# A change to a kernel

A Trainium2 kernel in Tile. Each change is traced through the code before it is run; then its result is given, and at the end why.

## The inputs

From the reference program:

~~~python
kernel_name = 'mk_seq_preln_d1_jaxref_r4_762ed8'
~~~

The reference program's inputs, by name, type and shape:

~~~text
L0_attn_x: float32 [8, 512, 256]
L0_attn_fWin: float32 [256, 1160]
L0_attn_fconvw: float32 [4, 1, 640]
L0_attn_fconvb: float32 [640]
L0_attn_fdtb: float32 [8]
L0_attn_fAlog: float32 [8]
L0_attn_fD: float32 [8]
L0_attn_fnormw: float32 [512]
L0_attn_fWout: float32 [512, 256]
L0_attn_bWin: float32 [256, 1160]
L0_attn_bconvw: float32 [4, 1, 640]
L0_attn_bconvb: float32 [640]
L0_attn_bdtb: float32 [8]
L0_attn_bAlog: float32 [8]
L0_attn_bD: float32 [8]
L0_attn_bnormw: float32 [512]
L0_attn_bWout: float32 [512, 256]
L0_attn_Wo: float32 [512, 256]
L0_attn_bo: float32 [256]
L0_ffn_W: float32 [256, 256]
L0_ffn_b: float32 [256]
L0_ffn_V_r: float32 [256, 32]
L0_ffn_C: float32 [256, 32]
~~~

## The kernel

This version passes the check below.

~~~python
from contextlib import ExitStack
import concourse.bass as bass
import concourse.tile as tile
from concourse import mybir
from concourse.masks import make_identity
from concourse._compat import with_exitstack
F32 = mybir.dt.float32
AF = mybir.ActivationFunctionType
ALU = mybir.AluOpType
PSUM = bass.MemoryType.PSUM
DRAM = bass.MemoryType.DRAM
P = 128
NB, L, DM = 8, 512, 256
NC = L // P
DI = 512
NS = 64
NH, HD = 8, 64
NK = DM // P
NBLK = DI // P
DPROJ = 2 * DI + 2 * NS + NH
XBC0, DT0 = DI, 2 * DI + 2 * NS
NSG = 2
R = 32
EPS = 1e-5
LOG1P_TERMS = 9
@with_exitstack
def tile_bimamba_ffn(
    ctx: ExitStack,
    tc: tile.TileContext,
    x: bass.AP,
    win: bass.AP,
    conv: bass.AP,
    heads: bass.AP,
    normw: bass.AP,
    wout_t: bass.AP,
    wo: bass.AP,
    bo: bass.AP,
    w_t: bass.AP,
    b_ffn: bass.AP,
    v_t: bass.AP,
    c_t: bass.AP,
    out: bass.AP,
):
    nc = tc.nc
    traced = nc.cur_bb.bb.instructions
    pinned = {"upto": len(traced)}
    def pin():
        for i in traced[pinned["upto"]:]:
            if i.engine in pinned:
                tc.add_manual_dep(
                    i, pinned[i.engine].name,
                    mybir.DependencyInfo(mybir.DependencyClass.NoSync, mybir.DependencyReason.DATA),
                    reason="order",
                )
            pinned[i.engine] = i
        pinned["upto"] = len(traced)
    pe, dve, act, pool, sp = nc.tensor, nc.vector, nc.scalar, nc.gpsimd, nc.sync
    const = ctx.enter_context(tc.tile_pool(name="const", bufs=1))
    dram = ctx.enter_context(tc.tile_pool(name="dram", bufs=2, space=DRAM))
    p_seed = ctx.enter_context(tc.tile_pool(name="p_seed", bufs=1, space=PSUM))
    p_proj = ctx.enter_context(tc.tile_pool(name="p_proj", bufs=3, space=PSUM))
    p_tr = ctx.enter_context(tc.tile_pool(name="p_tr", bufs=2, space=PSUM))
    p_y = ctx.enter_context(tc.tile_pool(name="p_y", bufs=2, space=PSUM))
    xin = ctx.enter_context(tc.tile_pool(name="xin", bufs=2))
    seqp = ctx.enter_context(tc.tile_pool(name="seq", bufs=2))
    small = ctx.enter_context(tc.tile_pool(name="small", bufs=2))
    convp = ctx.enter_context(tc.tile_pool(name="conv", bufs=2))
    chp = ctx.enter_context(tc.tile_pool(name="chunk", bufs=2))
    outp = ctx.enter_context(tc.tile_pool(name="outp", bufs=2))
    def ps(p, shape, name):
        return p.tile(shape, F32, name=name, tag=p.name)
    xt = {}
    def load(b, chunks=1):
        xt[b] = xin.tile([P, NC, DM], F32, name=f"x_{b}", tag="x")
        for c in range(0, NC, NC // chunks):
            cs = slice(c, c + NC // chunks)
            sp.dma_start(out=xt[b][:, cs], in_=x[b].rearrange("(c p) d -> p c d", p=P)[:, cs])
    win_sb = const.tile([P, 2, NK, DT0], F32, name="win_sb")
    wdt = const.tile([P, NK, 184], F32, name="wdt")
    conv_sb = const.tile([P, 2, NBLK + 1, 5], F32, name="conv_sb")
    normw_sb = const.tile([P, 2, NBLK], F32, name="normw_sb")
    bo_sb = const.tile([P, DM], F32, name="bo_sb")
    bf_sb = const.tile([P, DM], F32, name="bf_sb")
    dcol = const.tile([P, 2, NBLK], F32, name="dcol")
    dtb_col = const.tile([P, 1], F32, name="dtb_col")
    a_col = const.tile([P, 1], F32, name="a_col")
    def load_win(d, cols):
        sp.dma_start(out=win_sb[:, d, :, cols], in_=win[d].rearrange("(k p) n -> p k n", p=P)[:, :, cols])
    load(0, NC)
    for d in range(2):
        act.dma_start(out=conv_sb[:, d], in_=conv[d].rearrange("(k p) j -> p k j", p=P))
    load_win(0, slice(XBC0, DT0))
    load(1)
    load_win(1, slice(XBC0, DT0))
    pool.memset(wdt, 0.0)
    for d in range(2):
        act.dma_start(
            out=wdt[:, :, 56 + 64 * d:64 + 64 * d],
            in_=win[d].rearrange("(k p) n -> p k n", p=P)[:, :, DT0:DT0 + NH],
        )
        rows = slice(d * 64, (d + 1) * 64)
        for to, j in ((dtb_col, 0), (a_col, 1)):
            act.dma_start(
                out=to[rows, :], in_=heads[j, d].unsqueeze(0).unsqueeze(2).to_broadcast([NC * NSG, NH, 1])
            )
    for d in range(2):
        load_win(d, slice(0, XBC0))
    for d in range(2):
        sp.dma_start(out=normw_sb[:, d], in_=normw[d].rearrange("(k p) -> p k", p=P))
        for two in range(2):
            sp.dma_start(
                out=dcol[two * HD:(two + 1) * HD, d, :],
                in_=heads[2, d].rearrange("(k two) -> two k", two=2)[two:two + 1, :].to_broadcast([HD, NBLK]),
            )
    ident = const.tile([P, P], F32, name="ident")
    make_identity(nc, ident)
    seed = p_seed.tile([P, NC * P], F32, name="seed")
    ones = const.tile([P, 1], F32, name="ones")
    pool.memset(ones, 1.0)
    zeros = const.tile([P, P], F32, name="zeros")
    pool.memset(zeros, 0.0)
    neghalf = const.tile([P, NC], F32, name="neghalf")
    pool.memset(neghalf, -0.5)
    samed = const.tile([P, P], F32, name="samed")
    pool.memset(samed, 0.0)
    pool.memset(samed[:64, :64], 1.0)
    pool.memset(samed[64:, 64:], 1.0)
    fold = const.tile([P, 64], F32, name="fold")
    pool.tensor_tensor(fold, ident[:, :64], ident[:, 64:], ALU.add)
    cbd = []
    for i in range(2):
        cbd.append(const.tile([P, NC, 2, P], F32, name=f"cbd{i}"))
        pool.memset(cbd[i], 0.0)
    wy = const.tile([P, 2, NBLK, DM], F32, name="wy")
    wf = const.tile([P, NK, DM], F32, name="wf")
    staged = {}
    def load_weights():
        for d in range(2):
            wot = chp.tile([P, NK, DI], F32, name=f"wot{d}", tag="lam", bufs=6)
            sp.dma_start(out=wot, in_=wout_t[d].rearrange("(k p) n -> p k n", p=P))
            wo_sb = chp.tile([P, NK, DM], F32, name=f"wo_sb{d}", tag="yg", bufs=12)
            sp.dma_start(out=wo_sb, in_=wo[d * DM:(d + 1) * DM].rearrange("(k p) n -> p k n", p=P))
            staged[d] = wot, wo_sb
        wt_sb = chp.tile([P, NK, DM], F32, name="wt_sb", tag="yg", bufs=12)
        sp.dma_start(out=wt_sb, in_=w_t.rearrange("(k p) n -> p k n", p=P))
        vt_sb = outp.tile([R, DM], F32, name="vt_sb", tag="xh2")
        sp.dma_start(out=vt_sb, in_=v_t)
        ct_sb = outp.tile([R, DM], F32, name="ct_sb", tag="xh2")
        sp.dma_start(out=ct_sb, in_=c_t)
        staged["ffn"] = wt_sb, vt_sb, ct_sb
        sp.dma_start(out=bo_sb, in_=bo.to_broadcast([P, DM]))
        sp.dma_start(out=bf_sb, in_=b_ffn.to_broadcast([P, DM]))
    def prepare_wy(d):
        wot, wo_sb = staged[d]
        for blk in range(NBLK):
            pw = ps(p_y, [P, DM], f"pwy_{d}_{blk}")
            for k in range(NK):
                pe.matmul(
                    pw, lhsT=wot[:, k, blk * P:(blk + 1) * P], rhs=wo_sb[:, k, :],
                    start=(k == 0), stop=(k == NK - 1),
                )
            act.activation(wy[:, d, blk, :], pw, AF.Copy, scale=normw_sb[:, d, blk:blk + 1])
    def prepare_wf():
        wt_sb, vt_sb, ct_sb = staged["ffn"]
        for k in range(NK):
            pw = ps(p_y, [P, DM], f"pwf_{k}")
            pe.matmul(pw, lhsT=vt_sb[:, k * P:(k + 1) * P], rhs=ct_sb, start=True, stop=True)
            dve.tensor_tensor(wf[:, k, :], pw, wt_sb[:, k, :], ALU.add)
    def statistics(src, n, name, only=None, mv=None):
        if mv is None:
            mv = small.tile([P, n, 2], F32, name=f"{name}_mv", tag=f"mv{n}")
        for c in range(n) if only is None else only:
            st = small.tile([P, 6], F32, name=f"{name}_st{c}", tag="st", bufs=4)
            dve.bn_stats(st, src[:, c, :])
            dve.bn_aggr(mv[:, c, :], st)
        return mv
    def scales(mv, n, name):
        rs = small.tile([P, n], F32, name=f"{name}_rs", tag=f"lnrs{n}")
        nm = small.tile([P, n], F32, name=f"{name}_nm", tag=f"lnnm{n}")
        pool.tensor_scalar(rs, mv[:, :, 1], 1.0, EPS, ALU.mult, ALU.add)
        pool.tensor_tensor(rs, rs, neghalf[:, :n], ALU.pow)
        pool.tensor_tensor(nm, mv[:, :, 0], rs, ALU.mult)
        pool.tensor_scalar(nm, nm, -1.0, None, ALU.mult)
        return rs, nm
    seq = {b: {} for b in range(NB)}
    def stats1(b, c0):
        seq[b]["mv"] = statistics(xt[b], NC, f"ln1_{b}", range(c0, c0 + 2), seq[b].get("mv"))
    def scales1(b):
        seq[b]["rsnm"] = scales(seq[b].pop("mv"), NC, f"ln1_{b}")
    def norm1(b):
        rs, nm = seq[b].pop("rsnm")
        for c in range(NC):
            act.activation(
                xt[b][:, c, :], xt[b][:, c, :], AF.Identity, bias=nm[:, c:c + 1], scale=rs[:, c:c + 1]
            )
    def turn1(b, k):
        if k == 0:
            seq[b]["xhT"] = seqp.tile([P, NK, L], F32, name=f"xhT_{b}", tag="xhT", bufs=3)
        pt = ps(p_tr, [P, L], f"pxh_{b}_{k}")
        for c in range(NC):
            pe.transpose(pt[:, c * P:(c + 1) * P], xt[b][:, c, k * P:(k + 1) * P], ident)
        act.copy(seq[b]["xhT"][:, k, :], pt)
        if k == NK - 1:
            xt.pop(b)
    def sm(name, b0, shape=(P, P), bufs=1):
        return small.tile(list(shape), F32, name=f"{name}_{b0}", tag=name, bufs=bufs)
    F, W = slice(0, 64), slice(64, P)
    def steps_v(b0):
        pd = ps(p_tr, [P, P], f"pdt_{b0}")
        n = 0
        for i in range(NSG):
            for c in range(NC):
                w0 = 56 - (c * NSG + i) * NH
                for k in range(NK):
                    pe.matmul(
                        pd, lhsT=wdt[:, k, w0:w0 + P], rhs=seq[b0 + i]["xhT"][:, k, c * P:(c + 1) * P],
                        start=(n == 0), stop=(n == NSG * NC * NK - 1),
                    )
                    n += 1
        v = sm("v", b0)
        act.activation(v, pd, AF.Identity, bias=dtb_col[:, 0:1])
        return v
    class Steps:
        def __init__(self, b0, v):
            self.b0, self.v = b0, v
            self.r, self.dt, self.dec, self.wl = (sm(k, b0) for k in ("r", "dt", "dec", "wl"))
        def begin(m):
            pzu = ps(p_tr, [P, 2, P], f"pzu_{m.b0}")
            m.z, m.u = pzu[:, 0, :], pzu[:, 1, :]
            act.activation(m.u, m.v, AF.Abs)
            act.activation(m.u, m.u, AF.Exp, scale=-1.0)
        def ratio(m):
            dve.tensor_scalar(m.z, m.u, 2.0, None, ALU.add)
            dve.reciprocal(m.r, m.z)
            dve.tensor_tensor(m.z, m.u, m.r, ALU.mult)
            act.activation(m.u, m.z, AF.Square)
        def series(m):
            pol, u = m.r, m.u
            dve.tensor_scalar(pol, u, 1.0 / (2 * LOG1P_TERMS - 1), None, ALU.mult)
            for j in range(LOG1P_TERMS - 2, 0, -1):
                dve.scalar_tensor_tensor(pol, pol, 1.0 / (2 * j + 1), u, ALU.add, ALU.mult)
            dve.scalar_tensor_tensor(pol, pol, 1.0, m.z, ALU.add, ALU.mult)
            dve.tensor_scalar(u, m.v, 0.0, None, ALU.max)
            dve.scalar_tensor_tensor(m.dt, pol, 2.0, u, ALU.mult, ALU.add)
            dve.tensor_scalar(u, m.dt, a_col[:, 0:1], -1e30, ALU.mult, ALU.max)
            act.activation(u, u, AF.Exp)
            m.da = m.v
            act.copy(m.da, u)
        def decays(m):
            dec, wl, da, u = m.dec, m.wl, m.da, m.u
            dve.memset(wl[F, P - 1:P], 1.0)
            dve.memset(wl[W, 0:1], 1.0)
            dve.tensor_tensor_scan(wl[F, P - 2::-1], u[F, P - 1:0:-1], zeros[F, 1:], 1.0, ALU.mult, ALU.add)
            dve.tensor_tensor_scan(wl[W, 1:], u[W, :P - 1], zeros[W, 1:], 1.0, ALU.mult, ALU.add)
            dve.memset(da[F, 0:1], 0.0)
            dve.memset(da[W, P - 1:P], 0.0)
            dve.tensor_tensor_scan(dec[F], u[F], zeros[F], 1.0, ALU.mult, ALU.add)
            dve.tensor_tensor_scan(dec[W, ::-1], u[W, ::-1], zeros[W], 1.0, ALU.mult, ALU.add)
            g = {"rows": (m.dt, wl, dec)}
            g["dat"] = dram.tile([P, P], F32, name=f"dat_{m.b0}", tag="dat")
            g["dec"] = dram.tile([P, P], F32, name=f"dec_{m.b0}", tag="dec")
            sp.dma_start(out=g["dat"], in_=da)
            sp.dma_start(out=g["dec"], in_=dec)
            for i in range(NSG):
                seq[m.b0 + i]["g"], seq[m.b0 + i]["i"] = g, i
        def weigh(m):
            pool.tensor_tensor(m.wl, m.wl, m.dt, ALU.mult)
    def steps_by_token(b0):
        g = seq[b0]["g"]
        dt, wl, dec = g.pop("rows")
        pt = ps(p_tr, [P, 2, P], f"pdw_{b0}")
        pe.transpose(pt[:, 0, :], dt, ident)
        pe.transpose(pt[:, 1, :], wl, ident)
        g["dw"] = sm("dw", b0, (P, 2, P), bufs=2)
        act.copy(g["dw"], pt)
        last = sm("last", b0, (P, 64))
        act.activation(last[F], fold[F], AF.Copy, scale=dec[F, P - 1:P])
        act.activation(last[W], fold[W], AF.Copy, scale=dec[W, 0:1])
        pt = ps(p_tr, [P, NC, NSG * NH], f"ptot_{b0}")
        pe.matmul(pt.rearrange("p c j -> p (c j)"), lhsT=samed, rhs=last, start=True, stop=True)
        g["tot"] = sm("tot", b0, (P, NC, NSG * NH), bufs=2)
        act.copy(g["tot"][F], pt[F])
        act.copy(g["tot"][W], pt[W, ::-1, :])
    class Block:
        def __init__(self, b, d, blk):
            self.b, self.d, self.blk, self.s = b, d, blk, seq[b]
        def project(self):
            b, d, blk, s = self.b, self.d, self.blk, self.s
            if ("xc", d) not in s and blk < NBLK:
                s["xc", d] = seqp.tile([P, NBLK, L], F32, name=f"xc_{b}_{d}", tag="xc", bufs=4)
            c0 = XBC0 + blk * P
            pp = self.pp = ps(p_proj, [P, L], f"pp_{b}_{d}_{blk}")
            for k in range(NK):
                pe.matmul(
                    pp, lhsT=win_sb[:, d, k, c0:c0 + P], rhs=s["xhT"][:, k, :],
                    start=(k == 0), stop=(k == NK - 1),
                )
            if blk == NBLK:
                self.acc = convp.tile([P, L], F32, name=f"acc_{b}_{d}", tag="acc")
            else:
                self.acc = s["xc", d][:, blk, :]
            self.w = conv_sb[:, d, blk, :]
        def tap(self):
            act.activation(self.acc, self.pp, AF.Identity, bias=self.w[:, 4:5], scale=self.w[:, 3:4])
        def convolve(self):
            for j in range(1, 4):
                to, of = slice(j, L), slice(0, L - j)
                if self.d:
                    to, of = of, to
                dve.scalar_tensor_tensor(
                    self.acc[:, to], self.pp[:, of], self.w[:, 3 - j:4 - j], self.acc[:, to],
                    ALU.mult, ALU.add,
                )
        def silu(self):
            b, d, s = self.b, self.d, self.s
            if self.blk < NBLK:
                act.activation(self.acc, self.acc, AF.Silu)
                return
            if "bb" not in s:
                s["bb"] = seqp.tile([P, NC, P], F32, name=f"bb_{b}", tag="bb")
                s["cc"] = seqp.tile([P, NC, P], F32, name=f"cc_{b}", tag="cc")
            bs, cs = slice(0, NS), slice(NS, P)
            for to, rows in ((s["bb"], bs), (cbd[b % 2][:, :, d, :], cs), (s["cc"], cs)):
                half = to[d * NS:(d + 1) * NS]
                act.activation(
                    half if d == 0 else half[:, ::-1, :],
                    self.acc[rows, :].rearrange("p (c t) -> p c t", c=NC), AF.Silu,
                )
    def tokenwise_b(b):
        s = seq[b]
        pt = ps(p_tr, [P, NC, P], f"pbn_{b}")
        for c in range(NC - 1):
            pe.transpose(pt[:, c, :], s["bb"][:, c, :], ident)
        s["bn"] = seqp.tile([P, NC - 1, P], F32, name=f"bn_{b}", tag="bn")
        act.copy(s["bn"], pt[:, :NC - 1, :])
    def hb(ap):
        return ap.rearrange("p (h e) -> p h e", h=NH)
    class Pair:
        def __init__(self, b, c):
            self.b, self.c, self.s = b, c, seq[b]
            self.cn = (c, NC - 1 - c)
            self.tcol = [slice(n * P, (n + 1) * P) for n in self.cn]
            self.name = f"{b}_{c}"
            self.r0 = [d * 64 + (n * NSG + self.s["i"]) * NH for d, n in enumerate(self.cn)]
            self.xdt, self.xw = {}, {}
        def tile(self, tag, shape, bufs=2, d=""):
            return chp.tile(list(shape), F32, name=f"{tag}_{self.name}_{d}", tag=tag, bufs=bufs)
        def fetch(m):
            m.lam = [m.tile("lam", (P, NH, P), 6, d) for d in range(2)]
            for d in range(2):
                sp.dma_start(out=m.lam[d].rearrange("p h t -> p (h t)"), in_=m.spread("dat", d, P))
        def fetch_dec(m):
            if m.c:
                m.dec = m.tile("dec", (P, NH, P))
                for d in range(2):
                    sp.dma_start(
                        out=m.dec[d * NS:(d + 1) * NS].rearrange("p h t -> p (h t)"),
                        in_=m.spread("dec", d, NS),
                    )
        def spread(m, key, d, rows):
            of = m.s["g"][key][m.r0[d]:m.r0[d] + NH, :]
            return of.rearrange("h t -> (h t)").unsqueeze(0).to_broadcast([rows, NH * P])
        def scale_c(m):
            if m.c:
                pool.tensor_tensor(
                    m.dec, m.dec, m.s["cc"][:, m.c, :].unsqueeze(1).to_broadcast([P, NH, P]), ALU.mult
                )
        def scan(m, d):
            for a in range(2):
                lam = m.lam[d].rearrange("p (a h) t -> p a (h t)", a=2)[:, a, :]
                sd = seed
                if d:
                    lam, sd = lam[:, ::-1], seed[:, ::-1]
                dve.tensor_tensor_scan(lam, lam, sd, 0.0, ALU.mult, ALU.add)
        def turn(m, d):
            pt = ps(p_tr, [P, DI], f"pxs_{m.name}_{d}")
            for blk in range(NBLK):
                pe.transpose(pt[:, blk * P:(blk + 1) * P], m.s["xc", d][:, blk, m.tcol[d]], ident)
            m.xw[d] = m.tile("xs", (P, DI), 4, d)
            act.copy(m.xw[d], pt)
        def scale_x(m, d):
            dw = m.s["g"]["dw"]
            cols = slice(m.r0[d], m.r0[d] + NH)
            m.xdt[d] = m.tile("xdt", (P, DI), 4, d)
            for j, to in ((0, m.xdt[d]), (1, m.xw[d])):
                if j == 0 or m.c < NC - 1:
                    pool.tensor_tensor(
                        hb(to), hb(m.xw[d]), dw[:, j, cols].unsqueeze(2).to_broadcast([P, NH, HD]), ALU.mult
                    )
        def cb(m):
            m.pcb = ps(p_tr, [P, 2, P], f"cb_{m.name}")
            pe.matmul(
                m.pcb.rearrange("p d t -> p (d t)"), lhsT=m.s["bb"][:, m.c, :],
                rhs=cbd[m.b % 2][:, m.c].rearrange("p d t -> p (d t)"), start=True, stop=True,
            )
        def mix(m, d):
            dve.tensor_tensor(
                m.lam[d], m.lam[d], m.pcb[:, d, :].unsqueeze(1).to_broadcast([P, NH, P]), ALU.mult
            )
        def skip(m, d):
            yg = m.s["yg", d, m.cn[d]] = m.tile("yg", (P, NBLK, P), 12, d)
            for blk in range(NBLK):
                act.activation(
                    yg[:, blk, :], m.s["xc", d][:, blk, m.tcol[d]], AF.Copy, scale=dcol[:, d, blk:blk + 1]
                )
        def gate(m, d):
            if d == 0:
                m.sz = m.tile("sz", (P, 2, NBLK, P))
            pz = ps(p_proj, [P, NBLK, P], f"pz_{m.name}_{d}")
            for blk in range(NBLK):
                for k in range(NK):
                    pe.matmul(
                        pz[:, blk, :], lhsT=win_sb[:, d, k, blk * P:(blk + 1) * P],
                        rhs=m.s["xhT"][:, k, m.tcol[d]], start=(k == 0), stop=(k == NK - 1),
                    )
            m.pz = pz
        def gate_silu(m, d):
            act.activation(m.sz[:, d], m.pz, AF.Silu)
        def decay_state(m):
            if 0 < m.c < NC - 1:
                tot = m.s["g"]["tot"][:, m.c, m.s["i"] * NH:(m.s["i"] + 1) * NH]
                m.h_new = m.tile("h", (P, DI))
                pool.tensor_tensor(
                    hb(m.h_new), hb(m.s["h"]), tot.unsqueeze(2).to_broadcast([P, NH, HD]), ALU.mult
                )
        def outputs(m):
            m.py = [ps(p_y, [P, NBLK, P], f"py_{m.name}_{d}") for d in range(2)]
            def add(d, h, lhsT, rhs, first, last):
                blk, two = divmod(h, 2)
                pe.matmul(
                    m.py[d][two * HD:(two + 1) * HD, blk, :], lhsT=lhsT, rhs=rhs, start=first, stop=last,
                    skip_group_check=True,
                )
            order = [(d, 2 * blk + two) for blk in range(NBLK) for d in range(2) for two in range(2)]
            if m.c:
                for d, h in order:
                    rows = slice(d * NS, (d + 1) * NS)
                    add(d, h, m.s["h"][rows, h * HD:(h + 1) * HD], m.dec[rows, h, :], h < 2, False)
            for d in range(2):
                for h in range(NH):
                    add(d, h, m.xdt[d][:, h * HD:(h + 1) * HD], m.lam[d][:, h, :], m.c == 0 and h < 2, h >= NH - 2)
        def add_state(m):
            if m.c == NC - 1:
                return
            pst = ps(p_proj, [P, DI], f"pst_{m.name}")
            for d in range(2):
                rows = slice(d * NS, (d + 1) * NS)
                pe.matmul(pst[rows, :], lhsT=m.s["bn"][:, m.c, rows], rhs=m.xw[d], start=True, stop=True)
            if m.c == 0:
                m.h_new = m.tile("h", (P, DI))
                act.copy(m.h_new, pst)
            else:
                dve.tensor_tensor(m.h_new, m.h_new, pst, ALU.add)
            m.s["h"] = m.h_new
        def evict(m, d):
            yg = m.s["yg", d, m.cn[d]]
            dve.tensor_tensor(yg, m.py[d], yg, ALU.add)
        def times_gate(m, d):
            yg = m.s["yg", d, m.cn[d]]
            pool.tensor_tensor(yg, yg, m.sz[:, d], ALU.mult)
        def square(m, d):
            act.activation(m.sz[:, d], m.s["yg", d, m.cn[d]], AF.Square)
        def norm_sum(m):
            m.ss = ps(p_tr, [P, 2], f"ss_{m.name}")
            for d in range(2):
                pe.matmul(m.ss[:, d:d + 1], lhsT=m.sz[:, d, 0, :], rhs=ones, start=True, stop=True)
        def norm_mean(m):
            m.rs = small.tile([P, 2], F32, name=f"rms_{m.name}", tag="rms", bufs=8)
            dve.tensor_scalar(m.rs, m.ss, 1.0 / DI, EPS, ALU.mult, ALU.add)
        def norm_power(m):
            pool.tensor_tensor(m.rs, m.rs, neghalf[:, :2], ALU.pow)
            for d in range(2):
                m.s["rs", d, m.cn[d]] = m.rs[:, d:d + 1]
        def presum(m):
            sq = m.sz
            pool.tensor_tensor(sq[:, :, :2], sq[:, :, :2], sq[:, :, 2:], ALU.add)
            pool.tensor_tensor(sq[:, :, 0], sq[:, :, 0], sq[:, :, 1], ALU.add)
    class Tail:
        def __init__(self, b, c):
            self.b, self.c, self.s, self.name = b, c, seq[b], f"{b}_{c}"
            self.rows = slice(c * P, (c + 1) * P)
        def load(t):
            t.x1 = outp.tile([P, 1, DM], F32, name=f"x1_{t.name}", tag="x1", bufs=4)
            sp.dma_start(out=t.x1[:, 0, :], in_=x[t.b, t.rows, :])
        def bias1(t):
            pool.tensor_tensor(t.x1[:, 0, :], t.x1[:, 0, :], bo_sb, ALU.add)
        def project(t):
            t.pm = ps(p_proj if t.b == NB - 1 else p_y, [P, 2, DM], f"pm_{t.name}")
            for d in range(2):
                yg = t.s.pop(("yg", d, t.c))
                for blk in range(NBLK):
                    pe.matmul(
                        t.pm[:, d, :], lhsT=yg[:, blk, :], rhs=wy[:, d, blk, :],
                        start=(blk == 0), stop=(blk == NBLK - 1),
                    )
        def residual(t):
            for d in range(2):
                dve.scalar_tensor_tensor(
                    t.x1[:, 0, :], t.pm[:, d, :], t.s["rs", d, t.c], t.x1[:, 0, :], ALU.mult, ALU.add
                )
            t.mv = statistics(t.x1, 1, f"ln2_{t.name}")
        def scales(t):
            t.rs, t.nm = scales(t.mv, 1, f"ln2_{t.name}")
        def norm2(t):
            t.xh = outp.tile([P, DM], F32, name=f"xh2_{t.name}", tag="xh2")
            act.activation(t.xh, t.x1[:, 0, :], AF.Identity, bias=t.nm, scale=t.rs)
        def bias2(t):
            pool.tensor_tensor(t.x1[:, 0, :], t.x1[:, 0, :], bf_sb, ALU.add)
        def turn(t):
            pt = ps(p_tr, [P, NK, P], f"pxt_{t.name}")
            for k in range(NK):
                pe.transpose(pt[:, k, :], t.xh[:, k * P:(k + 1) * P], ident)
            t.xT = outp.tile([P, NK, P], F32, name=f"xT_{t.name}", tag="xT")
            act.copy(t.xT, pt)
        def ffn(t):
            t.pf = ps(p_y, [P, DM], f"pf_{t.name}")
            for k in range(NK):
                pe.matmul(t.pf, lhsT=t.xT[:, k, :], rhs=wf[:, k, :], start=(k == 0), stop=(k == NK - 1))
        def add_ffn(t):
            dve.tensor_tensor(t.x1[:, 0, :], t.pf, t.x1[:, 0, :], ALU.add)
        def store(t):
            sp.dma_start(out=out[t.b, t.rows, :], in_=t.x1[:, 0, :])
    blocks = [(d, blk) for blk in [NBLK, *range(NBLK)] for d in range(2)]
    first = {key: Block(0, *key) for key in blocks}
    xh = xt[0]
    halves = []
    for c0 in range(0, NC, 2):
        mv = statistics(xh[:, c0:c0 + 2], 2, f"ln1_0_{c0}")
        halves.append(scales(mv, 2, f"ln1_0_{c0}"))
    for half, (rs, nm) in enumerate(halves):
        c = 2 * half
        act.activation(xh[:, c, :], xh[:, c, :], AF.Identity, bias=nm[:, 0:1], scale=rs[:, 0:1])
        c += 1
        dve.tensor_scalar(xh[:, c, :], xh[:, c, :], rs[:, 1:2], nm[:, 1:2], ALU.mult, ALU.add)
    seq[0]["xhT"] = seqp.tile([P, NK, L], F32, name="xhT_0", tag="xhT", bufs=3)
    pt = [ps(p_tr, [P, L], f"pxh_0_{k}") for k in range(NK)]
    for c in range(NC):
        for k in range(NK):
            pe.transpose(pt[k][:, c * P:(c + 1) * P], xh[:, c, k * P:(k + 1) * P], ident)
    act.copy(seq[0]["xhT"][:, 0, :], pt[0])
    dve.tensor_copy(seq[0]["xhT"][:, 1, :], pt[1])
    xt.pop(0)
    for j in range(NC):
        dve.tensor_copy(seed[:, j * P:(j + 1) * P], ident)
    def projected(*key):
        first[key].project()
        first[key].tap()
    projected(0, NBLK)
    projected(0, 0)
    projected(0, 1)
    stats1(1, 0)
    first[0, NBLK].convolve()
    stats1(1, 2)
    scales1(1)
    norm1(1)
    for k in range(NK):
        turn1(1, k)
    first[0, NBLK].silu()
    v = steps_v(0)
    st = Steps(0, v)
    st.begin()
    act.activation(a_col, a_col, AF.Exp)
    first[0, 0].convolve()
    dve.tensor_scalar(a_col, a_col, -1.0, None, ALU.mult)
    st.ratio()
    first[0, 0].silu()
    projected(1, NBLK)
    first[0, 1].convolve()
    st.series()
    first[0, 1].silu()
    projected(1, 0)
    first[1, NBLK].convolve()
    st.decays()
    st.weigh()
    first[1, NBLK].silu()
    projected(1, 1)
    load_weights()
    first[1, 0].convolve()
    tokenwise_b(0)
    steps_by_token(0)
    first[1, 0].silu()
    projected(0, 2)
    first[1, 1].convolve()
    first[1, 1].silu()
    load(2)
    order = [(b, c) for b in range(NB) for c in range(NC)]
    n = len(order)
    pairs = {i: Pair(*order[i]) for i in range(2)}
    for i in range(2):
        pairs[i].fetch()
        pairs[i].fetch_dec()
    q = pairs[0]
    projected(1, 2)
    first[0, 2].convolve()
    first[0, 2].silu()
    projected(0, 3)
    first[1, 2].convolve()
    first[1, 2].silu()
    projected(1, 3)
    q.scan(0)
    first[0, 3].convolve()
    first[0, 3].silu()
    q.turn(0)
    q.scale_x(0)
    first[1, 3].convolve()
    q.skip(0)
    first[1, 3].silu()
    q.gate(0)
    q.gate_silu(0)
    q.turn(1)
    q.scale_x(1)
    q.gate(1)
    q.gate_silu(1)
    q.cb()
    q.skip(1)
    q.mix(0)
    q.scan(1)
    q.mix(1)
    prepare_wy(0)
    prepare_wy(1)
    prepare_wf()
    pin()
    todo = {}
    for b in range(1, NB):
        if b == 1:
            share = ((0, 0, 4), (0, 1, 3), (0, 2, 3))
        elif b % NSG:
            share = ((b - 2, 3, 3), (b - 1, 0, 3), (b - 1, 1, 2), (b - 1, 2, 2))
        else:
            share = ((b - 2, 3, 3), (b - 1, 0, 1), (b - 1, 1, 3), (b - 1, 2, 3))
        k = 0
        for bb, c, m in share:
            todo[bb, c] = [Block(b, *blocks[k + j]) for j in range(m)]
            k += m
    ends = [(b, c) for b in range(NB) for c in (1, 2, 0, 3)]
    begin = [min(j + NC - 1, n - 1 + (j % NC) // 2) if j >= n - NC else j + NC - 1 for j in range(n)]
    tails = {}
    def when(t, *what):
        for one in t if isinstance(t, list) else [t]:
            if one is not None:
                for w in what:
                    getattr(one, w)()
    def begun(at):
        return [tails[j] for j in range(n) if begin[j] == at]
    st = late = before = None
    for i in range(n + 2):
        p, q = pairs.get(i), pairs.get(i + 1)
        b, c = order[i] if i < n else (NB, 0)
        t, t0 = begun(i), begun(i - 1)
        work = todo.get((b, c), [])
        work = work + [None] * (4 - len(work))
        even = b % NSG == 0
        ahead = b + 2 if even else b + 1
        if i + 2 < n:
            pairs[i + 2] = Pair(*order[i + 2])
            pairs[i + 2].fetch()
        if even and c == 0 and b + 3 < NB:
            load(b + 3)
        if not even and c == 1 and b + 3 < NB:
            load(b + 3)
        when(t0, "scales", "norm2", "bias2")
        when(before, "norm_power")
        if p:
            p.decay_state()
        when(late, "silu")
        if p:
            p.outputs()
            for d in range(2):
                p.evict(d)
                p.times_gate(d)
            p.add_state()
        if q:
            for d in range(2):
                q.turn(d)
        when(work[0], "project")
        if p:
            for d in range(2):
                p.square(d)
        when(work[0], "tap")
        when(t0, "turn")
        if q:
            q.cb()
            q.gate(0)
            q.gate_silu(0)
            for d in range(2):
                q.scale_x(d)
        if st and c == 0:
            st.begin()
            st.ratio()
        if q:
            for d in range(2):
                q.scan(d)
            q.skip(0)
        when(work[0], "convolve", "silu")
        if q:
            q.mix(0)
            q.mix(1)
        if st and c == 0:
            st.series()
            st.decays()
            st.weigh()
        when(t0, "ffn", "add_ffn")
        when(t, "bias1")
        if p:
            p.presum()
        if q:
            q.scale_c()
        when(t, "project", "residual")
        if even and 1 <= c <= 2 and ahead + 1 < NB:
            stats1(ahead + 1, 2 * c - 2)
        if even and c == 0 and ahead < NB:
            stats1(ahead, 2)
            if b == 0:
                stats1(ahead, 0)
            scales1(ahead)
        if not even and c == 3 and b + 3 < NB:
            stats1(b + 3, 0)
        if even and c == 2 and ahead + 1 < NB:
            scales1(ahead + 1)
        when(work[1], "project", "tap")
        if q:
            q.skip(1)
        when(work[1], "convolve")
        if q:
            q.gate(1)
            q.gate_silu(1)
        when(work[1], "silu")
        if p:
            p.norm_sum()
            p.norm_mean()
        if c == 0 and b + 1 < NB:
            tokenwise_b(b + 1)
        for w in work[2:]:
            when(w, "project", "tap", "convolve")
        if b == 0:
            when(work[3], "silu")
        late, before = work[2], p
        if i + 2 < n:
            pairs[i + 2].fetch_dec()
        when(t0, "store")
        for j in range(n):
            if begin[j] == i + 1:
                tails[j] = Tail(*ends[j])
                tails[j].load()
        if even and c in (1, 3) and ahead < NB:
            one = ahead + (c == 3)
            norm1(one)
            turn1(one, 0)
            turn1(one, 1)
            if c == 3:
                st = Steps(ahead, steps_v(ahead))
        if not even and c == 1 and st:
            steps_by_token(ahead)
            st = None
        pairs.pop(i, None)
        pin()
def kernel(**inputs):
    import numpy as np
    import concourse.bacc as bacc
    from concourse.bass_utils import run_bass_kernel_spmd
    g = {k: np.asarray(v) for k, v in inputs.items()}
    def both(name):
        return [g[f"L0_attn_f{name}"], g[f"L0_attn_b{name}"]]
    arrays = {
        "x": g["L0_attn_x"],
        "win": np.stack(both("Win")),
        "conv": np.stack(
            [np.concatenate([w[:, 0, :].T, b[:, None]], axis=1) for w, b in zip(both("convw"), both("convb"))]
        ),
        "heads": np.stack([np.stack(both(n)) for n in ("dtb", "Alog", "D")]),
        "normw": np.stack(both("normw")),
        "wout_t": np.stack([w.T for w in both("Wout")]),
        "wo": g["L0_attn_Wo"],
        "bo": g["L0_attn_bo"][None, :],
        "w_t": g["L0_ffn_W"].T,
        "b_ffn": g["L0_ffn_b"][None, :],
        "v_t": g["L0_ffn_V_r"].T,
        "c_t": g["L0_ffn_C"].T,
    }
    arrays = {f"in_{k}_dram": np.ascontiguousarray(v) for k, v in arrays.items()}
    nc = bacc.Bacc("TRN2", target_bir_lowering=False, num_devices=1)
    args = [
        nc.dram_tensor(k, v.shape, mybir.dt.from_np(v.dtype), kind="ExternalInput").ap()
        for k, v in arrays.items()
    ]
    args.append(nc.dram_tensor("out_0_dram", (NB, L, DM), F32, kind="ExternalOutput").ap())
    with tile.TileContext(nc) as tc:
        tile_bimamba_ffn(tc, *args)
    r = run_bass_kernel_spmd(nc, [arrays], core_ids=[0])
    return r.results[0]["out_0_dram"]
~~~

## The check

Each version is built for the chip and then run in the instruction-level simulator with its race detector on. The run must end, and the outputs must be finite and agree with the reference within bounds. A version can fail by a data race, a semaphore race, a deadlock, NaN or inf, wrong values, a read of memory that it has not written, or a refusal by the build. The simulator fills memory that was never written with NaN and refuses most reads of bytes that still belong to an earlier tile. Tile gives a tile its slot at its first write; tiles of one tag take their slots in the order in which the code first writes them, while other ready work may be reordered; a deadlock over slots is found when the kernel is built. The race detector takes semaphore waits and drains, with what follows from them, as order. Queue order serves between TensorE's matmuls and transposes, except in the row-tile case below; on another engine it does not order a compute instruction's write after an earlier compute instruction's read, whatever the distance. It also counts as data races, when nothing orders them, two engines on one PSUM bank and 32-partition quadrant, reads included; two matmuls from different row tiles of one tiling mode into one bank and quadrant; and two Pool instructions in which different Q7 cores both read or both write the same 16 partitions, the cores being counted from each operand's start partition. A wait on an engine's compute instruction covers its earlier compute instructions. Most reads of SBUF or PSUM bytes last written under another tensor's name are refused, padding included.

## Change 1, to the kernel above

~~~diff
--- before.py
+++ after.py
@@ -217,22 +217,21 @@
                         start=(n == 0), stop=(n == NSG * NC * NK - 1),
                     )
                     n += 1
-        v = sm("v", b0)
+        v, e = sm("v", b0), sm("dec", b0)
         act.activation(v, pd, AF.Identity, bias=dtb_col[:, 0:1])
-        return v
+        act.activation(e, v, AF.Abs)
+        act.activation(e, e, AF.Exp, scale=-1.0)
+        return v, e
     class Steps:
-        def __init__(self, b0, v):
-            self.b0, self.v = b0, v
-            self.r, self.dt, self.dec, self.wl = (sm(k, b0) for k in ("r", "dt", "dec", "wl"))
-        def begin(m):
+        def __init__(self, b0, v, e):
+            self.b0, self.v, self.dec = b0, v, e
+            self.r, self.dt, self.wl = (sm(k, b0) for k in ("r", "dt", "wl"))
+        def ratio(m):
             pzu = ps(p_tr, [P, 2, P], f"pzu_{m.b0}")
             m.z, m.u = pzu[:, 0, :], pzu[:, 1, :]
-            act.activation(m.u, m.v, AF.Abs)
-            act.activation(m.u, m.u, AF.Exp, scale=-1.0)
-        def ratio(m):
-            dve.tensor_scalar(m.z, m.u, 2.0, None, ALU.add)
+            dve.tensor_scalar(m.z, m.dec, 2.0, None, ALU.add)
             dve.reciprocal(m.r, m.z)
-            dve.tensor_tensor(m.z, m.u, m.r, ALU.mult)
+            dve.tensor_tensor(m.z, m.dec, m.r, ALU.mult)
             act.activation(m.u, m.z, AF.Square)
         def series(m):
             pol, u = m.r, m.u
@@ -556,9 +555,7 @@
     for k in range(NK):
         turn1(1, k)
     first[0, NBLK].silu()
-    v = steps_v(0)
-    st = Steps(0, v)
-    st.begin()
+    st = Steps(0, *steps_v(0))
     act.activation(a_col, a_col, AF.Exp)
     first[0, 0].convolve()
     dve.tensor_scalar(a_col, a_col, -1.0, None, ALU.mult)
@@ -643,9 +640,9 @@
     def begun(at):
         return [tails[j] for j in range(n) if begin[j] == at]
     st = late = before = None
-    for i in range(n + 2):
-        p, q = pairs.get(i), pairs.get(i + 1)
-        b, c = order[i] if i < n else (NB, 0)
+    for i in range(n):
+        p, q = pairs[i], pairs.get(i + 1)
+        b, c = order[i]
         t, t0 = begun(i), begun(i - 1)
         work = todo.get((b, c), [])
         work = work + [None] * (4 - len(work))
@@ -654,58 +651,57 @@
         if i + 2 < n:
             pairs[i + 2] = Pair(*order[i + 2])
             pairs[i + 2].fetch()
-        if even and c == 0 and b + 3 < NB:
-            load(b + 3)
-        if not even and c == 1 and b + 3 < NB:
+        if (c == 0 if even else c == 1) and b + 3 < NB:
             load(b + 3)
         when(t0, "scales", "norm2", "bias2")
         when(before, "norm_power")
-        if p:
-            p.decay_state()
+        p.decay_state()
         when(late, "silu")
-        if p:
-            p.outputs()
-            for d in range(2):
-                p.evict(d)
-                p.times_gate(d)
-            p.add_state()
+        p.outputs()
+        for d in range(2):
+            p.evict(d)
+            p.times_gate(d)
+        p.add_state()
         if q:
             for d in range(2):
                 q.turn(d)
         when(work[0], "project")
-        if p:
-            for d in range(2):
-                p.square(d)
+        for d in range(2):
+            p.square(d)
         when(work[0], "tap")
         when(t0, "turn")
+        if even and c in (1, 3) and ahead < NB:
+            turn1(ahead + (c == 3), 0)
+            turn1(ahead + (c == 3), 1)
         if q:
             q.cb()
             q.gate(0)
             q.gate_silu(0)
             for d in range(2):
                 q.scale_x(d)
+            q.scan(0)
         if st and c == 0:
-            st.begin()
             st.ratio()
         if q:
-            for d in range(2):
-                q.scan(d)
+            q.scan(1)
             q.skip(0)
-        when(work[0], "convolve", "silu")
+        if not (st and c == 0):
+            when(work[0], "convolve", "silu")
         if q:
             q.mix(0)
             q.mix(1)
+        when(t0, "ffn", "add_ffn")
         if st and c == 0:
             st.series()
-            st.decays()
-            st.weigh()
-        when(t0, "ffn", "add_ffn")
         when(t, "bias1")
-        if p:
-            p.presum()
+        p.presum()
         if q:
             q.scale_c()
         when(t, "project", "residual")
+        if st and c == 0:
+            st.decays()
+            st.weigh()
+            when(work[0], "convolve", "silu")
         if even and 1 <= c <= 2 and ahead + 1 < NB:
             stats1(ahead + 1, 2 * c - 2)
         if even and c == 0 and ahead < NB:
@@ -725,10 +721,11 @@
             q.gate(1)
             q.gate_silu(1)
         when(work[1], "silu")
-        if p:
-            p.norm_sum()
-            p.norm_mean()
-        if c == 0 and b + 1 < NB:
+        p.norm_sum()
+        p.norm_mean()
+        if even and c in (0, 2) and ahead < NB:
+            norm1(ahead + (c == 2))
+        if c == 2 and b + 1 < NB:
             tokenwise_b(b + 1)
         for w in work[2:]:
             when(w, "project", "tap", "convolve")
@@ -742,18 +739,25 @@
             if begin[j] == i + 1:
                 tails[j] = Tail(*ends[j])
                 tails[j].load()
-        if even and c in (1, 3) and ahead < NB:
-            one = ahead + (c == 3)
-            norm1(one)
-            turn1(one, 0)
-            turn1(one, 1)
-            if c == 3:
-                st = Steps(ahead, steps_v(ahead))
+        if even and c == 3 and ahead < NB:
+            st = Steps(ahead, *steps_v(ahead))
         if not even and c == 1 and st:
             steps_by_token(ahead)
             st = None
-        pairs.pop(i, None)
+        pairs.pop(i)
         pin()
+    t, t0 = begun(n), begun(n - 1)
+    when(before, "norm_power")
+    when(t0, "scales", "norm2", "bias2")
+    when(t, "bias1")
+    when(t[:1], "project")
+    when(t0, "turn")
+    when(t[1:], "project")
+    when(t[:1], "residual", "scales", "norm2", "bias2")
+    when(t0, "ffn", "add_ffn", "store")
+    when(t[1:], "residual", "scales", "norm2", "bias2")
+    when(t, "turn", "ffn", "add_ffn", "store")
+    pin()
 def kernel(**inputs):
     import numpy as np
     import concourse.bacc as bacc
~~~

### Trace

1. Hunks, in order.
 - `steps_v`: adds `e = sm("dec", b0)`, written by ACT (Abs, then Exp); returns `v, e`. Tag "dec", bufs=1.
 - `Steps`: takes `dec` from outside; `begin` is gone. `ratio` now creates `pzu` (p_tr) and reads `m.dec` in place of `m.u`.
 - Preamble: `st = Steps(0, *steps_v(0))`, no `begin`.
 - Loop head: `range(n)`, `pairs[i]`, load condition merged.
 - Body: `turn1` moves from the iteration's end to after the tail's turn; `scan(0)` goes before `ratio`; `ffn` goes before `series`; `decays`, `weigh` and, in that case, work[0]'s convolve/silu go after the tail's residual.
 - `norm1` moves to c 0 and 2; `tokenwise_b` moves from c==0 to c==2.
 - End: `steps_v` stays at even c==3; the last two iterations become an explicit epilogue.

2. Names. The only `begin()` calls were in the preamble and in `if st and c == 0`; both are removed. The list `begin` is separate. `series` and `decays` read `m.r, m.u, m.z, m.dt, m.wl, m.dec, m.v`: r, dt, wl, dec and v come from `__init__`, z and u from `ratio`, which is called first in both places. Every name is bound before use.

3. Is `dec` written before `ratio` reads it? `act.activation(e, v, AF.Abs)` writes all 128x128, then Exp in place. `ratio` computes z = dec+2, r = 1/z, z = dec*r, u = z squared. Algebraically and in fp32 storage this is the former u/(u+2). The product has two SBUF inputs, both from partition 0, and a 4-byte PSUM output; no instruction has two PSUM tensor inputs. The Trainium skill's PSUM page allows fp32 VectorE writes. Legal, same values.

4. Can the earlier write of tag "dec" (one slot) wait on a later reader? dec_0's readers are `ratio`, the DMA in `decays`, and `last` in `steps_by_token(0)`, all in the preamble. dec_2 is first written at (0,3). Its readers end at (1,1) with `steps_by_token(2)`; dec_4 starts at (2,3), dec_6 at (4,3). Each first write follows the old tile's last reader. Within one tile, the DVE scans in `decays` overwrite bytes that DVE read in `ratio`; Tile tracks this WAR from access history and emits the waits. The two scans cover `dec[F]` and `dec[W]`, so no stale exponent remains.

5. p_tr has two banks. At (1,0): turn(0), turn(1) are copied out, tail turn is copied out, then `cb` takes one bank and `pzu` the other. pcb is read until `mix(1)`, pzu until the scans in `decays`. Does any p_tr tile begin between them? skip, ffn (p_y), bias1, presum, scale_c, tail project (p_y, as t.b is 0, 2 or 4 here and never 7) and residual take none. The next is `ss`, in pcb's bank, after mix. In the preamble pd is read into v, pzu starts in `ratio`, and only p_proj tiles appear before `decays`; `tokenwise_b(0)` follows. It closes.

6. p_proj has three banks. At odd b, c=0 the order is pst (read in `add_state`), work[0].pp, pz of gate(0), then convolve, then pz of gate(1). The even-b share `(b - 1, 0, 1)` gives one block, so work[1] is None. At most two are live before convolve. Deferred block index 3 is key (1,0), an xc block of b+1, whose first reader is `turn` at (b,3). No bb/cbd write is deferred.

7. `pin()` chains each engine in traced order, so a slot deadlock needs a first write traced before the old tile's last access. xhT, bufs=3: xhT_2 at (0,1) takes the free slot. xhT_3 at (0,3), now mid-iteration, takes xhT_0's slot. Last reader of xhT_0: gate(0)/gate(1) for pair (0,3), at i=2. In i=3 q is (1,0). xhT_4 at (2,1) replaces xhT_1, last read at i=6; xhT_5 at (2,3) replaces xhT_2, last read at i=10. Last trip: xhT_7 at (4,3) replaces xhT_4, last read at (4,2). Closed.

8. Does `norm1` have its statistics? (0,0): stats1(2,2), stats1(2,0), scales1(2), then norm1(2). (0,1): turn1(2), later stats1(3,0). (0,2): stats1(3,2), scales1(3), norm1(3). (0,3): turn1(3), then steps_v(2), which reads xhT_2 and xhT_3. For ahead=4, `stats1(4,0)` is at (1,3) and the rest at (2,0). At b=6 ahead is 8 and all is skipped. x slots: x_4 is loaded at (1,1) after turn1(2) at (0,1); x_5 at (2,0) after turn1(3) at (0,3); x_7 at (4,0) after turn1(5) at (2,3). The merged load condition is equal to the old pair.

9. `tokenwise_b(b+1)` at (b,2). bb_1 is written by work[0], work[1] at (0,0); bb_2 at (0,3), read at (1,2). Would bb_2 overtake a reader in its slot? It takes bb_0's, last read by `cb` for pair (0,3) at i=2. bb_3 at (1,3) takes bb_1's, whose readers tokenwise at (0,2) and cb at i=6 precede. bn_{b+1} is first read in `add_state` at (b+1,0), two iterations later; it replaces bn_{b-1}, last read at (b-1,2). Closed.

10. Epilogue. n=32, and `begin` for j=27..31 is 30,31,31,32,32. At i=31 `begin[j] == i + 1` creates tails 30 and 31, so t=[30,31] = chunks 0 and 3 of b=7, t0=[28,29]. x1, bufs=4: 30 and 31 take the slots of 26 and 27; 27 is stored as t0 at i=31, before that load.
 - `before` is pair 31: `norm_power` finishes its rs before any residual. `("yg", 1, 0)` and `("yg", 0, 3)` come from pair 31, gated in i=31.
 - xh2, bufs=2: xh_28 and xh_29 are written by t0 norm2 and read by t0 turn; xh_30's norm2 follows that turn, xh_31 too.
 - mv1, bufs=2: mv_28 and mv_29 are read by t0 scales before residual of 30.
 - xT, bufs=2: xT_28/29 are read by t0 ffn before t turn.
 - p_proj holds pm_30 and pm_31, two of three; p_y's pf tiles are each consumed by add_ffn at once.
 - Does each tail run every method once? t0: scales, norm2, bias2, turn, ffn, add_ffn, store. t: bias1, project, residual, scales, norm2, bias2, turn, ffn, add_ffn, store. The four last stores happen. `late` after i=31 is work[2] of (7,3), None, so no silu is lost.

11. Loop bounds: `pairs[i]` exists for 0 and 1 from the preamble and for 2..31 from `pairs[i + 2]`. At i=31 `pairs.get(32)` is None, and q uses are guarded.

12. Races. Moved Pool instructions (scales, bias1, bias2, norm_power, weigh) all start at partition 0 over 128 partitions, so the same Q7 cores meet the same partitions. In pzu, DVE and ACT share a bank; the dependency tracker serializes same-bank pairs of two engines within a tensor. The row-tiled matmuls of `outputs` keep their order, and p_y tiles still begin in the same sequence, each released by its evict.

13. Space: no tag, shape or bufs grew; "dec" already existed with the same shape.

14. Weighing: no fault was met. The riskiest new access is the early ACT write into the single "dec" slot; `steps_by_token(ahead)` at odd c==1, before the next `steps_v` at even c==3, closes it. The second is pzu held across the tail's work, closed by the absence of any p_tr tile before `decays`. The forecast is a pass.

Verdict before the run: it passes the check (chance of passing: 93 in 100).

### Result

The version passed the check.

## Why change 1 passed

A near version deadlocked:

~~~text
DeadlockException: Deadlock detected!
Tile xh2_7_3_6345 (needed by I-6346, InstActivation from kernel.py::505) is waiting for a slot of tag 'xh2' of pool 'outp' (bufs=2); all of that tag's slots are held by xh2_7_0_6320, xh2_7_2_6295.
If the tiles on a line above must be live at the same time, raise bufs= for their tag or give some of them another tag.
  line 788, in kernel: with tile.TileContext(nc) as tc:
~~~

From that version to this one:

~~~diff
--- before.py
+++ after.py
@@ -749,10 +749,13 @@
     t, t0 = begun(n), begun(n - 1)
     when(before, "norm_power")
-    for one in t0:
-        when(one, "scales", "norm2", "bias2")
-    for one in t:
-        when(one, "bias1", "project", "residual", "scales", "norm2", "bias2")
-    for one in t0 + t:
-        when(one, "turn", "ffn", "add_ffn", "store")
+    when(t0, "scales", "norm2", "bias2")
+    when(t, "bias1")
+    when(t[:1], "project")
+    when(t0, "turn")
+    when(t[1:], "project")
+    when(t[:1], "residual", "scales", "norm2", "bias2")
+    when(t0, "ffn", "add_ffn", "store")
+    when(t[1:], "residual", "scales", "norm2", "bias2")
+    when(t, "turn", "ffn", "add_ffn", "store")
     pin()
 def kernel(**inputs):
~~~

The riskiest place is the epilogue. Tag `xh2` has two slots, yet four tails pass through: `t0` (7_1, 7_2) and `t` (7_0, 7_3). `when(t0, "turn")` now precedes both `norm2` calls of `t`, so the transposes that free the two slots are traced first.

In the near version, `when(one, "bias1", "project", "residual", "scales", "norm2", "bias2")` ran for all of `t` before any turn. The message says xh2_7_3 waits while xh2_7_0 and xh2_7_2 hold the slots, so xh2_7_1 had already been released. The rest of the cycle is read from the code, since the message does not name it:
- `for one in t0 + t` put 7_1's `ffn` on PE before 7_2's turn.
- That `ffn` needs `act.copy(t.xT, pt)`, which `pin()` holds behind 7_3's `norm2` on ACT.
- 7_3's `norm2` waits for the slot that only 7_2's turn frees.

Here both turns of `t0` stand before any `ffn`, and their `xT` copies stand before the `norm2` of `t`, so no such cycle can form. The rule that decides it comes from the message (two slots, all held) and from the per-engine order edges in `pin()`.

The trace in hindsight. The forecast was right. Step 10 decided it: its `xh2` line, "xh_30's norm2 follows that turn, xh_31 too", is the order that the near version lacked.

Step 12 is false in "each released by its evict": `evict` reads only the `py` tiles, while p_y's `pf` tiles are released by `add_ffn` and its `pm` tiles by `residual`. The sequence that the step claims still holds.

The recounts in steps 4 to 10 agree with the code. Step 14 ranks the `dec` slot and `pzu` as the riskiest and leaves out `xh2`, which the near run shows to be the fragile one. The pass settles the doubts over slots and banks for the simulator and build only; a chip run is not run.

To carry over. When tail stages are regrouped under per-engine order edges, list the users of each small tag in traced order on every engine. Check that each release, and everything ahead of it on its own engine, can finish without the instruction that waits for the slot.
